# A change to a kernel

A Trainium2 kernel in raw Bass. Each change is traced through the code before it is run; then its result is given, and at the end why.

## The inputs

From the reference program:

~~~python
kernel_name = 'mk_hybrid_d2_jaxref_r8_8602c6'
~~~

The reference program's inputs, by name, type and shape:

~~~text
L0_attn_a_x: float32 [1, 2048, 128]
L0_attn_a_Wq: float32 [128, 512]
L0_attn_a_Wk: float32 [128, 512]
L0_attn_a_Wv: float32 [128, 128]
L0_attn_a_Wg: float32 [128, 128]
L0_attn_a_Wgk1: float32 [128, 16]
L0_attn_a_Wgk2: float32 [16, 512]
L0_attn_a_bgk2: float32 [512]
L0_attn_a_Wo: float32 [128, 128]
L0_attn_a_gnw: float32 [32]
L0_attn_b_Lambda: float32 [64]
L0_attn_b_log_dt: float32 [1]
L0_attn_b_B: float32 [64, 128]
L0_attn_b_C: float32 [128, 64]
L0_attn_b_D: float32 [128]
L0_ffn_w1_w: float32 [512, 128]
L0_ffn_w1_s: float32 [512]
L0_ffn_w2_w: float32 [512, 128]
L0_ffn_w2_s: float32 [512]
L0_ffn_h1_w: float32 [512, 512]
L0_ffn_h1_s: float32 [512]
L0_ffn_h2_w: float32 [512, 512]
L0_ffn_h2_s: float32 [512]
L0_ffn_w3_w: float32 [128, 512]
L0_ffn_w3_s: float32 [128]
L1_attn_a_W_dkv: float32 [128, 32]
L1_attn_a_W_uk: float32 [32, 512]
L1_attn_a_W_uv: float32 [32, 512]
L1_attn_a_W_dq: float32 [128, 64]
L1_attn_a_W_uq: float32 [64, 512]
L1_attn_a_W_qr: float32 [64, 256]
L1_attn_a_W_kr: float32 [128, 32]
L1_attn_a_W_out: float32 [512, 128]
L1_attn_a_idx_wq: float32 [128, 256]
L1_attn_a_idx_wk: float32 [128, 64]
L1_attn_a_idx_w: float32 [4]
L1_attn_a_raw_delta: float32 [16]
L1_attn_b_W_q: float32 [128, 128]
L1_attn_b_b_q: float32 [128]
L1_attn_b_W_k: float32 [128, 128]
L1_attn_b_b_k: float32 [128]
L1_attn_b_W_v: float32 [128, 128]
L1_attn_b_b_v: float32 [128]
L1_attn_b_W_o: float32 [128, 128]
L1_attn_b_b_o: float32 [128]
L1_ffn_w_gate: int32 [384, 128]
L1_ffn_w_up: int32 [384, 128]
L1_ffn_w_down: int32 [128, 384]
~~~

## The kernel

This version passes the check below. Parts that the changes do not touch are left out, as marked.

~~~python
from contextlib import ExitStack
import numpy as np
import concourse.bass as bass
from concourse import mybir
F32 = mybir.dt.float32
F32R = mybir.dt.float32r
I32 = mybir.dt.int32
U32 = mybir.dt.uint32
ALU = mybir.AluOpType
ACT = mybir.ActivationFunctionType
P = 128
T = 2048
C = 512
# ... lines 14 to 16 left out
LN0 = 2
# ... lines 18 to 22 left out
KTOP, LW = 96, 64
# ... lines 24 to 30 left out
WIN = LW + GQ
# ... lines 32 to 39 left out
NM2 = HID2 // P
LH, LDK = 16, 8
INT_SCALE = float(np.float32(1.0 / 127.0))
def shape_tables():
# ... lines 44 to 46 left out
    t["center"] = (np.eye(P) - 1.0 / P).astype(f32)
# ... lines 48 to 59 left out
    half = DR // 2
# ... lines 61 to 77 left out
    first = np.broadcast_to(x < LW, (P, WIN))
    t["score_mask"] = np.where(np.concatenate([own, near], 1), 0, NEG).astype(f32)
    t["score_mask_first"] = np.where(np.concatenate([own, first], 1), 0, NEG).astype(f32)
# ... lines 81 to 89 left out
class Steps:
# ... lines 91 to 97 left out
    def did(self, ins):
        self.k += 1
        ins.then_inc(self.sem, 1)
        self.eng.wait_ge(self.sem, self.base + self.loop + self.k)
def hybrid_kernel(nc, d, out):
    with ExitStack() as ctx:
# ... lines 104 to 112 left out
        xn = sb("xn", [P, T])
# ... lines 114 to 117 left out
        ident, center, mean_col = (load(n) for n in ("ident", "center", "mean_col"))
# ... lines 119 to 146 left out
        def part(*shape, parts=P):
# ... lines 148 to 163 left out
        eG = [part(GH, P) for _ in range(2)]
        qg = [part(GH, P) for _ in range(2)]
        emG, kI, kIT, AT = (part(GH, P) for _ in range(4))
        assert at[0] == ARENA_0
        gWq, gWk, Wm = part(GH * GDK), part(GH * GDK), part(GH, GDK)
        zb = [part(GH, P) for _ in range(2)]
        decay = [part(GH, P) for _ in range(2)]
        cum = [part(GH, P) for _ in range(2)]
        og_sig = part(C)
        vt = [part(P) for _ in range(2)]
        S, S_in = [part(P) for _ in range(2)], part(P)
# ... lines 175 to 178 left out
        gate = part(T)
# ... lines 180 to 192 left out
        o_sq = [part(C) for _ in range(2)]
        o_cols = [part(C // P * GH, GDV) for _ in range(2)]
        at[0] = ARENA_0 + 18 * 512
        o_sd = part(2, C // P * GH)
# ... lines 197 to 240 left out
        i_gated, i_sq, i_sd, i_gate = over("int_gated", [NM2, C]), over("int_sq", [C]), over("int_sd", [C]), over("int_gate", [2, C // 2])
# ... lines 242 to 244 left out
        i_part, lk = over("int_part", [C // 2]), over("lin_keys", [4, P])
        KV_sb, lv = over("lin_keys_x_values", [2 * P]), over("lin_keys_values", [4, 2 * P])
        qf, lq, rd = (place(n, early_offset + 4 * a, shape) for n, a, shape in (
# ... lines 248 to 250 left out
        gate_f, up_f, down_f = (w[:].bitcast(F32) for w in (gate_w, up_w, down_w))
# ... lines 252 to 276 left out
        ln_centered, ln_squared, ln_var, ln_sd, ln_diag, ln_inv, ln_applied = (
            sem("ln_" + n) for n in ("centered", "squared", "var", "sd", "diagonal", "inverse_spread", "applied"))
        dve_step, act_step, pool_step = sem("dve_step"), sem("act_step"), sem("pool_step")
        LOADS = {
            s_tab: ["ident", "center", "mean_col", "ones", "cols", "Wgk1", "Wgk2"],
# ... lines 282 to 298 left out
        (f_w, f_x_hi, f_x, f_up, f_silu, f_gated, f_gated_hi, f_a, f_hid, f_gelu, f_gelu_hi, f_lo, f_down) = (
            sem("ffn_" + n) for n in (
                "weights_rounded", "x_hi", "x_split", "up", "silu", "gated", "gated_hi", "gated_split", "hidden",
                "gelu", "gelu_hi", "gelu_split", "down"))
# ... lines 303 to 312 left out
            sem("index_" + n) for n in ("scores", "relu", "first_head", "head_added", "picked", "permuted", "ready"))
        fixed_rows = sem("fixed_rows")
        gathered = [[sem(f"gathered{b}_{g}") for g in range(NG)] for b in range(2)]
        q_loaded, a_q = sem("queries_loaded"), sem("queries_regrouped")
        v_loaded = [sem(f"local_values_loaded{b}") for b in range(2)]
        (a_gt, a_gts, a_s, a_max, a_exp_s, a_pt, a_pts, a_pv, a_rsum, a_pn, a_otc, a_y, a_x) = (
            sem("attn_" + n) for n in (
                "rows_turned", "rows_rotated", "scores", "max", "probs", "probs_turned",
                "probs_copied", "values", "sum_inverted", "probs_normed", "out_copied", "projected",
                "added"))
        (l_q, l_qr, l_qf, l_W, l_m, l_mc, l_den, l_rd, l_qn, l_y) = (
            sem("lin_" + n) for n in (
                "q", "q_relu", "q_features", "weights_ready", "merged", "merged_copied", "den",
                "den_inverse", "q_normed", "projected"))
        e_up, e_sig, e_a, e_down, e_x, e_kv, e_lk, e_lv, e_KVs, e_KV = (
            sem("tail_" + n) for n in (
                "up", "gate", "gated", "down", "added", "kv", "keys", "values", "keys_x_values",
                "keys_x_values_added"))
        (n_w, n_x_hi, n_x, n_up, n_silu, n_gated, n_gated_hi, n_a, n_down) = (
            sem("int_" + n) for n in ("weights_ready", "x_hi", "x_split", "up", "silu", "gated", "gated_hi",
                                      "gated_split", "down"))
        stored = sem("stored")
        ATTN_LAG = 4
        PICK_SLOTS = NG * NT - 13
# ... lines 337 to 343 stand in the diff
        def pieces_at(s):
            return [(c, s - s0) for c, s0 in PIECE_SLOT.items() if 0 <= s - s0 < NPIECE]
        def piece_ends_at(s):
            return pieces_at(s - 1)
# ... lines 348 to 376 stand in the diff
            return KTOP if i == 0 else i * P + P - LW
        def index_units(i):
            W = index_width(i)
            return [(s0, min(C, W - s0), h) for s0 in range(0, W, C) for h in range(NIH)]
        UNITS_BEFORE = [sum(len(index_units(k)) for k in range(i)) for i in range(NT + 1)]
        N_ROUNDS = JG // 8
        def heads_added(u):
            return u - (u + NIH - 1) // NIH
        SUMS = [[((i, "sum", u), w + 60) for u, (_, w, _) in enumerate(index_units(i))] for i in range(NT)] + [[]]
        PICKS = [[((i, "mask", 0), 190)] +
                 [((i, what, r), index_width(i) + 60) for r in range(N_ROUNDS) for what in ("max", "index", "drop")
                  if (what, r) != ("drop", N_ROUNDS - 1)] +
                 [((i, "turn", 0), 100), ((i, "rows", 0), 100)] for i in range(NT)]
        def cost(todo):
            return sum(c for _, c in todo)
        def spread(todo, first, last):
            run, total = 0, cost(todo)
            for step, c in todo:
                SLOT_STEPS[int(first + (last - first) * run / total) + (step[1] == "rows")].append(step)
                run += c
        SLOT_STEPS = [[] for _ in range(SLOTS)]
        spread(SUMS[FRONT], 0, 1)
        start, per_slot = 1, (cost(sum(SUMS[FRONT + 1:] + PICKS[FRONT:], []))) / (PICK_SLOTS - 1)
# ... lines 400 to 411 left out
        def regroups(s):
            i, at_ = divmod(s - ATTN_LAG, NG)
# ... lines 414 to 425 left out
        LNT, X_LIN = 4 * L_INT0, 4 * L_TOPK + 4
        LNF = LNT + 2 * len(GROUP_TILES)
        NORMS = ((L_GLA, 0), (L_GLA, 1), (L_FFN0, 0), (L_FFN0, 1), (L_SSM, 0), (L_FFN1, 0), (L_SSM, 1), (L_FFN1, 1),
                 (L_TOPK, 0), (L_TOPK, 1))
        SVC_ACT = {0: ("center", 2), 1: ("columns", 2), 2: ("gate", 1), 3: ("center", 3), 4: ("columns", 3),
                   5: ("squares", 0), 6: ("gate", 2), 8: ("center", 4), 9: ("columns", 4), 10: ("squares", 1),
                   11: ("gate", 3), 12: ("squares", 2), 13: ("center", 5), 14: ("columns", 5)}
# ... lines 433 to 442 left out
        def _(sp):
# ... lines 444 to 519 left out
            for s in range(SLOTS):
# ... lines 521 to 532 left out
                i, at_ = divmod(s - ATTN_LAG, NG)
# ... lines 534 to 545 left out
        def _(pool):
            steps = Steps(pool, pool_step)
# ... lines 548 to 550 left out
            def gla():
                def out_gate(c):
                    pool.wait_ge(g_gs, c + 1)
                    pool.tensor_tensor(chunk(gate, c), chunk(gate, c), og_sig, ALU.mult).then_inc(g_gate, 1)
# ... lines 555 to 563 left out
            def x_round(R, which=(0, 1)):
                k, r = HALVES[R]
                for u in which:
                    pool.wait_ge(ln_applied, LN0 + norm_index(k, r) + u + 1)
                    if R > 0:
                        pool.wait_ge(f_up, 8 * R)
                    pool.tensor_copy(x_hi[:, u, :], xn[:, (2 * r + u) * C:(2 * r + u + 1) * C]).then_inc(f_x_hi, 1)
# ... lines 571 to 606 left out
        def _(pe):
            def mm(out_, lhsT, rhs, start=True, stop=True, **kw):
                return pe.matmul(out_, lhsT, rhs, start=start, stop=stop, **kw)
            def norm_center(k, r, which=(0, 1)):
                for u in which:
                    n = norm_index(k, r) + u
                    pe.wait_ge(x_ready, n + 1)
                    pe.wait_ge(ln_applied, LN0 + n - 1)
                    mm(bank[4 + u], center[:], chunk(x, 2 * r + u)).then_inc(ln_centered, 1)
            def norm_var(k, r, which=(0, 1)):
                for u in which:
                    pe.wait_ge(ln_squared, norm_index(k, r) + u + 1)
                    mm(bank[6 + u], ones[:], chunk(xn, 2 * r + u)).then_inc(ln_var, 1)
            def center_chunk(n, o_):
                pe.wait_ge(x_ready, n + 1)
                mm(o_, center[:], chunk(x, n % 4)).then_inc(ln_centered, 1)
# ... lines 623 to 644 left out
            def gla():
                def merge_gates():
                    strip = P // GH
                    for h in range(GH):
                        rows_ = slice(h * strip, (h + 1) * strip)
                        mm(bank[h][:, 0:P], Wgk1[rows_, :], Wgk2[rows_, :], tile_position=(h * strip, 0)).then_inc(t_wm, 1)
                def logits(m, o_):
                    pe.wait_ge(ln_applied, LN0 + m * P // C + 1)
                    for h in range(GH):
                        last = mm(o_[:, h * P:h * P + P], Wm[:, h, :], xn[:, m * P:(m + 1) * P])
                    last.then_inc(g_z, 1)
                def out_gate(c, o_):
                    mm(o_, gWg[:], chunk(xn, c)).then_inc(g_og, 1)
                def keys(n):
                    tokens = xn[:, n * P:(n + 1) * P]
# ... lines 660 to 662 left out
                    mm(bank[2][:, 0:P], tokens, gWv[:]).then_inc(g_v, 1)
                    for h in range(GH):
                        last = mm(bank[1][:, h * P:h * P + P], gWk[:, h * GDK:(h + 1) * GDK], tokens)
                    last.then_inc(g_proj, 1)
                def queries(n):
                    tokens = xn[:, n * P:(n + 1) * P]
# ... lines 669 to 671 left out
                    for h in range(GH):
                        last = mm(bank[0][:, h * P:h * P + P], gWq[:, h * GDK:(h + 1) * GDK], tokens)
                    last.then_inc(g_proj, 1)
                def act_service_read(i):
                    name, c = SVC_ACT.get(i, ("", 0))
                    if name == "center":
# ... lines 678 to 684 left out
                def act_service(i):
                    name, c = SVC_ACT.get(i, ("", 0))
                    if name == "center":
# ... lines 688 to 694 left out
                def dve_service_read(i):
                    name, c = SVC_DVE.get(i, ("", 0))
                    if name == "spread":
                        pe.wait_ge(ln_applied, LN0 + c + 1)
# ... lines 699 to 710 left out
                def tile(i, u):
# ... lines 712 to 730 left out
                    if i == 0:
                        pe.wait_ge(g_ogx, 1)
                        pe.wait_ge(ln_applied, LN0 + 2)
# ... lines 734 to 746 left out
                    for h in range(GH):
                        mm(bank[3][GDV * h:GDV * h + GDV, 0:P], vt[u][:, GDV * h:GDV * h + GDV], AT[:, h, :],
                           stop=False, tile_position=(0, GDV * h), skip_group_check=True)
                    for half in range(2):
# ... lines 751 to 755 left out
                        for h in range(GH):
                            last = mm(bank[3][GDV * h:GDV * h + GDV, lo_:hi_], S[half][:, GDV * h:GDV * h + GDV],
                                      qg[u][:, h, lo_:hi_], start=False, stop=True, tile_position=(0, GDV * h),
                                      skip_group_check=True)
# ... lines 760 to 772 left out
                pe.wait_ge(ln_applied, LN0 + 1)
# ... lines 774 to 778 left out
            def ffn_up(R, j):
                u, m = divmod(j, NM)
# ... lines 781 to 796 left out
            def ffn_half(R):
# ... lines 798 to 855 left out
                if R < 3:
                    k, r = HALVES[R + 1]
                    for u in range(2):
                        ffn_up(R + 1, u)
                        pe.wait_ge(ln_applied, LN0 + norm_index(k, r) + u + 1)
# ... lines 861 to 868 left out
            def ssm_in(r):
                pe.wait_ge(s_ssm, N_SSM)
                for u in range(2):
                    pe.wait_ge(ln_applied, LN0 + norm_index(L_SSM, r) + u + 1)
                    mm(bank[4 + u][0:64, :], sBT[:], chunk(xn, 2 * r + u)).then_inc(ss_u, 1)
# ... lines 874 to 876 left out
            def merge_weights():
                pe.wait_ge(t_w, 64)
                pe.wait_ge(ln_applied, LN0 + norm_index(L_TOPK, 0) + 2)
# ... lines 880 to 898 left out
            def piece(c, k):
                name, o_, tokens = PIECES[k], piece_bank(c, k), xn[:, c * C:(c + 1) * C]
                if c < FRONT:
                    if NPIECE * c + k >= 4:
                        bank_released(*divmod(NPIECE * c + k - 4, NPIECE))
# ... lines 904 to 907 left out
                if name == "ik":
                    pe.wait_ge(ln_applied, LN0 + 4 * L_TOPK + c + 1)
                    last = mm(o_, Wik[:], tokens)
                elif name[:2] == "iq":
                    h = int(name[2])
                    last = mm(o_, Wiq[:, h * P:(h + 1) * P], tokens)
                elif name == "cq":
                    last = mm(o_[0:DCQ, :], Wdq[:], tokens)
                elif name == "raw":
                    last = mm(o_[0:ROW, :], Wkeys[:], tokens)
# ... lines 918 to 931 left out
            def topk_front():
# ... lines 933 to 939 left out
                pe.wait_ge(ln_applied, LN0 + 4 * L_TOPK + 4)
# ... lines 941 to 967 left out
            def index_turn(i):
# ... lines 969 to 973 left out
                for tq in range(4):
                    last = mm(turned_rows[JG * tq:JG * tq + JG, :], idx_f, ident[:, tq:P:4],
                              tile_position=(0, JG * tq), skip_group_check=True)
# ... lines 977 to 1010 left out
            def values(n):
# ... lines 1012 to 1017 left out
                mm(o_, Vloc[b][:, g, :], PTl[n % 2], True, False, skip_group_check=True)
                for j in range(4):
                    last = mm(o_[:, j * w:(j + 1) * w], G[b][:, g * 4 + j, 2 * DR:ROW],
                              PTg[n % 2][:, j * w:(j + 1) * w], False, True, skip_group_check=True)
                last.then_inc(a_pv, 1)
            def out_project(i):
                pe.wait_ge(a_otc, NG * (i + 1))
                for h in range(NH):
                    last = mm(score_bank(NG * i + NG - 1)[:, 3 * P:4 * P], Muv[:, h, :], OT[i % 2][:, h, :], h == 0, h == NH - 1,
                              skip_group_check=True)
# ... lines 1028 to 1053 left out
            def tail_released(g, k):
                (name, n), L = TAIL[g][k], 2 * g + TAIL[g][k][1]
                if name == "center":
                    pe.wait_ge(ln_applied, LN0 + LNT + L + 1)
                elif name == "var":
                    pe.wait_ge(ln_sd, LNT + L + 1)
                elif name == "unit":
                    pe.wait_ge(e_a, UNITS_OF[g] + n + 1)
                elif name == "down":
                    pe.wait_ge(e_x, g + 1)
                elif name == "kv":
                    pe.wait_ge(e_lv, KV_OF[g] + n + 1)
                elif name == "lq":
                    pe.wait_ge(l_qr, n + 1)
                else:
                    pe.wait_ge(e_KV, g + 1)
            def tail_step(g, k):
                (name, n), o_, L = TAIL[g][k], tail_bank(g, k), 2 * g + TAIL[g][k][1]
                tokens = tail_tokens(g, name, n)
                W, before = tokens.stop - tokens.start, TAIL_STEPS.index((g, k)) - 2
                if g == LASTG:
                    if k >= 4:
                        tail_released(g, k - 4)
                elif before >= 0:
                    tail_released(*TAIL_STEPS[before])
                else:
                    bank_released(NCH - 1, NPIECE + before)
                if name == "center":
                    if n == 0:
                        pe.wait_ge(a_x, sum(GROUP_TILES[g]))
                    else:
                        pe.wait_ge(e_x, g + 1)
                    mm(o_[:, 0:W], center[:], x[:, tokens]).then_inc(ln_centered, 1)
                elif name == "var":
# ... lines 1088 to 1108 stand in the diff
                    last.then_inc(e_kv, 1)
                elif name == "lq":
                    pe.wait_ge(ln_applied, LN0 + LNT + 2 * n + 2)
                    mm(o_, lWqT[:], xn[:, tokens]).then_inc(l_q, 1)
                else:
                    if g == LASTG:
                        pe.wait_ge(e_KV, NCH - 1)
                        mm(o_[:, 0:2 * P], ident[:], KV_sb, True, False, skip_group_check=True)
                    pe.wait_ge(e_lk, KV_OF[g] + 2)
                    for j in range(4):
                        for o2, w_, r_ in ((o_[:, 0:P], lv[:, j, P:2 * P], lk[:, j, :]), (o_[:, P:2 * P], lk[:, j, :], ones[:])):
                            last = mm(o2, w_, r_, g != LASTG and j == 0, j == 3, skip_group_check=True)
                    last.then_inc(e_KVs, 1)
            def last_chunk():
                pe.wait_ge(a_x, NT)
# ... lines 1124 to 1131 stand in the diff
                mm(bank[4], lWqT[:], xn[:, (NCH - 1) * C:NCH * C]).then_inc(l_q, 1)
            def last_stages():
                def den(c):
                    pe.wait_ge(l_qf, c + 1)
                    mm(bank[c], KVm[:, 1, :], chunk(qf, c)).then_inc(l_den, 1)
                def merge():
                    pe.wait_ge(l_qr, NCH)
                    mm(bank[4][:, 0:P], KVm[:, 0, :], lWoT[:]).then_inc(l_m, 1)
                def project(c):
                    if c == 0:
                        pe.wait_ge(l_mc, 1)
                    if c >= 2:
                        pe.wait_ge(x_ready, X_LIN + c - 1)
                    pe.wait_ge(l_qn, c + 1)
                    mm(bank[4 + c % 2], merged, chunk(qf, c)).then_inc(l_y, 1)
                def centered(c):
                    pe.wait_ge(x_ready, X_LIN + c + 1)
                    if c >= 2:
                        pe.wait_ge(l_rd, c - 1)
                    mm(bank[(6, 7, 0, 1)[c]], center[:], chunk(x, c)).then_inc(ln_centered, 1)
                def variance(c):
                    pe.wait_ge(ln_squared, LNF + c + 1)
                    if c < 2:
# ... lines 1155 to 1158 left out
                def unit(j):
                    c, m = divmod(j, NM2)
                    if j == 0:
                        pe.wait_ge(x_ready, X_LIN + NCH)
                    elif j == 1:
                        pe.wait_ge(ln_applied, LN0 + LNF + 2)
# ... lines 1165 to 1172 left out
                def down(c):
                    if c < 2:
                        pe.wait_ge(ln_applied, LN0 + LNF + c + 3)
                    else:
                        pe.wait_ge(x_ready, X_LIN + NCH + c - 1)
                    for kk in range(NM2):
                        pe.wait_ge(n_a, NM2 * c + kk + 1)
                        w, at_ = down_w[:, kk * P:kk * P + P], c % 2 * NM2 + kk
                        mm(bank[c % 2], w, a_hi[:, at_, :], kk == 0, False)
                        last = mm(bank[c % 2], w, a_lo[:, at_, :], False, kk == NM2 - 1)
# ... lines 1183 to 1199 left out
                unit(0)
                variance(3)
                for j in range(1, NCH * NM2):
                    unit(j)
                    if j % NM2 == 1 and j > NM2:
                        down(j // NM2 - 1)
                down(NCH - 1)
# ... lines 1207 to 1216 left out
        def _(act):
            steps = Steps(act, act_step)
            fn = nc.scalar.activation
            def center_square(n, o_):
# ... lines 1221 to 1223 left out
                fn(chunk(xn, n % 4), o_, ACT.Copy)
                fn(sq[:, n % 2, :], o_, ACT.Square).then_inc(ln_squared, 1)
            def inverse_columns(n, o_):
# ... lines 1227 to 1229 left out
                steps.did(fn(sd_col[:, n % 2, :], o_[:, 0:C // P], ACT.Ln, bias=eps_col))
                fn(sd_col[:, n % 2, :], sd_col[:, n % 2, :], ACT.Exp, scale=-0.5).then_inc(ln_sd, 1)
            def gla_rms(c, o_):
# ... lines 1233 to 1235 left out
                steps.did(fn(o_sd[:, c % 2, :], o_[:, 0:C // P * GH], ACT.Ln, bias=eps_col))
                fn(o_sd[:, c % 2, :], o_sd[:, c % 2, :], ACT.Exp, scale=-0.5).then_inc(g_rms, 1)
# ... lines 1238 to 1240 left out
            def gla_square(i):
                c, j = divmod(i, C // P)
# ... lines 1243 to 1246 left out
            def gla():
                def gate_log(m):
# ... lines 1249 to 1251 left out
                    steps.did(fn(decay[m % 2], zb[m % 2], ACT.Abs))
                    steps.did(fn(decay[m % 2], decay[m % 2], ACT.Exp, scale=-1.0))
                    fn(decay[m % 2], decay[m % 2], ACT.Ln, bias=one_col).then_inc(g_ln, 1)
                def out_gate(c, o_):
# ... lines 1256 to 1259 left out
                    fn(og_sig, o_, ACT.Exp, scale=-1.0).then_inc(g_ogx, 1)
                    act.wait_ge(g_ogx, c + 1)
                    steps.did(fn(og_sig, og_sig, ACT.Ln, bias=one_col))
                    fn(og_sig, og_sig, ACT.Exp, scale=-1.0).then_inc(g_gs, 1)
                def prepare(n, u):
# ... lines 1265 to 1268 left out
                    fn(eG[u], cum[u], ACT.Exp, scale=1.0 / 16)
                    fn(emG, cum[u], ACT.Exp, scale=-1.0 / 16).then_inc(g_exp, 1)
# ... lines 1271 to 1273 left out
                def service(i):
                    name, c = SVC_ACT.get(i, ("", 0))
                    if name == "center":
# ... lines 1277 to 1310 left out
            def norm_square(k, r, which=(0, 1)):
                for u in which:
                    act.wait_ge(ln_centered, norm_index(k, r) + u + 1)
                    fn(chunk(xn, 2 * r + u), bank[4 + u], ACT.Square).then_inc(ln_squared, 1)
            def norm_spread(k, r, which=(0, 1)):
                if (k, r) != (L_TOPK, 1) and which != (0,):
                    act.preload_act_table_set("natural_log_exp_and_others")
                for u in which:
                    act.wait_ge(ln_var, norm_index(k, r) + u + 1)
                    own = chunk(xn, 2 * r + u)
                    steps.did(fn(own, bank[6 + u], ACT.Ln, scale=1.0 / P, bias=eps_col))
                    fn(own, own, ACT.Exp, scale=-0.5).then_inc(ln_sd, 1)
            def ffn_half(R):
                for j in range(2 * NM):
# ... lines 1325 to 1327 left out
                    fn(f_silu_sb[:, j % 2, :], bank[2 * (j % 2)], ACT.Silu, scale=w1s[:, j % NM:j % NM + 1])\
# ... lines 1329 to 1338 left out
                if R == 0:
                    act.wait_ge(s_ssm, N_SSM)
                    fn(a_exp, lam[:], ACT.Exp)
                    fn(a_dt, log_dt[:], ACT.Exp).then_inc(ss_a, 1)
                    act.wait_ge(ss_a, 2)
                    fn(a_dec, a_neg, ACT.Exp, scale=-1.0).then_inc(ss_a, 1)
                act.preload_act_table_set("gelu_and_others")
                for q in range(4 * NM):
# ... lines 1347 to 1352 left out
                    fn(f_full[:, q % 4, :], bank[m], ACT.Gelu, scale=sc[:, m:m + 1]).then_inc(f_gelu, 1)
# ... lines 1354 to 1374 left out
            def piece(c, k):
                name, o_ = PIECES[k], piece_bank(c, k)
                at_, ring = slice(c * C, (c + 1) * C), slice(c % 2 * C, c % 2 * C + C)
# ... lines 1378 to 1388 left out
                elif name == "raw":
# ... lines 1390 to 1392 left out
                    steps.did(fn(raw[0:2 * DR, :], o_[0:2 * DR, :], ACT.Abs))
                elif name[:2] == "qp":
                    if name == "qp0":
                        act.wait_ge(t_rot, 4 * c)
                    steps.did(fn(mu[:, int(name[2]), :], o_, ACT.Abs))
# ... lines 1398 to 1406 left out
            def piece_exp(c, k):
                if softplus_of(c, k):
                    a = softplus_of(c, k)[0]
                    steps.did(fn(a, a, ACT.Exp, scale=-1.0))
# ... lines 1411 to 1440 left out
            def index_relu(i, k):
# ... lines 1442 to 1447 left out
                if h == 0:
# ... lines 1449 to 1451 left out
                    fn(I_s[:, i % 2, s0:s0 + w], relu[:, 0, 0:w], ACT.Copy, scale=iw[:, 0:1]).then_inc(i_first, 1)
# ... lines 1453 to 1462 left out
            def probs(n):
# ... lines 1464 to 1466 left out
                fn(Pr[n % 2], Sm[n % 2], ACT.Exp, scale=-1.0, bias=least[:, n % 2:n % 2 + 1],
                   accum_out=ssum[:, n % 2:n % 2 + 1]).then_inc(a_exp_s, 1)
            def probs_norm(n):
                b = n % 2
                act.wait_ge(a_exp_s, n + 1)
                steps.did(fn(rsum[:, b:b + 1], ssum[:, b:b + 1], ACT.Ln))
                fn(rsum[:, b:b + 1], rsum[:, b:b + 1], ACT.Exp, scale=-1.0).then_inc(a_rsum, 1)
                act.wait_ge(a_rsum, n + 1)
                fn(Pr[n % 2], Pr[n % 2], ACT.Copy, scale=rsum[:, n % 2:n % 2 + 1]).then_inc(a_pn, 1)
# ... lines 1476 to 1489 left out
            def topk():
# ... lines 1491 to 1516 left out
                        tail_gate(c, k)
                act.wait_ge(t_store_l, STORES_L * NCH)
                steps.leave(steps.k, 1)
            def tail_step(g, k):
                (name, n), o_, L = TAIL[g][k], tail_bank(g, k), 2 * g + TAIL[g][k][1]
                tokens = tail_tokens(g, name, n)
                W = tokens.stop - tokens.start
                if name == "center":
                    act.wait_ge(ln_centered, LNT + L + 1)
                    if L == 0:
                        act.wait_ge(t_rot, 4 * NCH)
                        act.wait_ge(t_store_q, STORES_Q * NCH)
                        act.wait_ge(t_store_g, STORES_Q * NCH)
                    else:
                        act.wait_ge(ln_var, LNT + L)
                    fn(i_sq[:, 0:W], o_[:, 0:W], ACT.Square).then_inc(ln_squared, 1)
                elif name == "var":
                    act.wait_ge(ln_var, LNT + L + 1)
                    if L >= 1:
                        act.wait_ge(ln_applied, LN0 + LNT + L)
                    steps.did(fn(i_sd[:, 0:W], o_[:, 0:W], ACT.Ln, scale=1.0 / P, bias=eps_col))
                    fn(i_sd[:, 0:W], i_sd[:, 0:W], ACT.Exp, scale=-0.5).then_inc(ln_sd, 1)
                elif name == "unit":
                    U = UNITS_OF[g] + n
# ... lines 1541 to 1556 stand in the diff
                if c >= 2:
                    act.wait_ge(l_qf, c - 1)
                fn(lq[:, c % 2, :], o_, ACT.Relu, bias=lbq[:]).then_inc(l_qr, 1)
            def last_chunk():
                for k in range(len(FINAL)):
                    tail_step(LASTG, k)
                    tail_log(LASTG, k)
                    tail_gate(LASTG, k)
                lin_queries(NCH - 1, bank[4])
            def last_stages():
                def den_inverse(c):
                    act.wait_ge(l_den, c + 1)
                    steps.did(fn(rd[:, c, :], bank[c], ACT.Ln, bias=eps_lin_col))
                    fn(rd[:, c, :], rd[:, c, :], ACT.Exp, scale=-1.0).then_inc(l_rd, 1)
                def square(c):
                    act.wait_ge(ln_centered, LNF + c + 1)
                    if c >= 2:
                        act.wait_ge(ln_var, LNF + c - 1)
                    fn(f_sq[:, c % 2, :], bank[(6, 7, 0, 1)[c]], ACT.Square).then_inc(ln_squared, 1)
                def spread_inverse(c):
                    act.wait_ge(ln_var, LNF + c + 1)
                    if c >= 2:
                        act.wait_ge(ln_applied, LN0 + LNF + c - 1)
                    steps.did(fn(f_sd[:, c % 2, :], bank[2 + c % 2], ACT.Ln, scale=1.0 / P, bias=eps_col))
                    fn(f_sd[:, c % 2, :], f_sd[:, c % 2, :], ACT.Exp, scale=-0.5).then_inc(ln_sd, 1)
                def x_round(c):
                    act.wait_ge(ln_applied, LN0 + LNF + c + 1)
                    if c >= 2:
                        act.wait_ge(n_up, NM2 * (c - 1))
                    fn(x_hi[:, c % 2, :], chunk(xn, c), ACT.Copy).then_inc(n_x_hi, 1)
                def gated_round(j):
                    c, m = divmod(j, NM2)
# ... lines 1589 to 1591 left out
                    fn(a_hi[:, c % 2 * NM2 + m, :], f_full[:, j % 4, :], ACT.Copy).then_inc(n_gated_hi, 1)
# ... lines 1593 to 1607 left out
                for j in range(NCH * NM2):
# ... lines 1609 to 1611 left out
                    fn(f_silu_sb[:, j % 2, :], bank[4 + 2 * (j % 2)], ACT.Silu, scale=INT_SCALE).then_inc(n_silu, 1)
                    if j >= 1:
                        gated_round(j - 1)
                    if j in (NM2, 2 * NM2):
                        x_round(j // NM2 + 1)
                gated_round(NCH * NM2 - 1)
# ... lines 1618 to 1621 left out
            steps.leave(steps.k, 1)
# ... lines 1623 to 1627 left out
        def _(dve):
            v = nc.vector
            steps = Steps(dve, dve_step)
            def diagonal(n):
# ... lines 1632 to 1634 left out
                v.tensor_tensor(inv_diag[:, n % 2, :].rearrange("p (j t) -> p j t", t=P),
                                ident[:].unsqueeze(1).to_broadcast([P, C // P, P]),
                                sd_col[:, n % 2, :].unsqueeze(2).to_broadcast([P, C // P, P]), ALU.mult)\
                    .then_inc(ln_diag, 1)
            def apply_inverse(n, o_):
                dve.wait_ge(ln_inv, n + 1)
                v.tensor_tensor(chunk(xn, n % 4), chunk(xn, n % 4), o_, ALU.mult).then_inc(ln_applied, 1)
            def gla_normed(c, o_):
                dve.wait_ge(g_ort, c + 1)
                v.tensor_tensor(chunk(oT, c), chunk(oT, c), o_, ALU.mult).then_inc(g_on, 1)
# ... lines 1645 to 1647 left out
            def gla_read_out(n):
                dve.wait_ge(g_osq, n + 1)
                dve.wait_ge(g_gate, n * P // C + 1)
                tokens = slice(n * P, (n + 1) * P)
                v.scalar_tensor_tensor(oT[:, tokens], bank[3][:, 0:P], gnw[:], gate[:, tokens], ALU.mult, ALU.mult)\
# ... lines 1653 to 1655 left out
            def gla():
# ... lines 1657 to 1660 left out
                def cumulate(m):
                    dve.wait_ge(g_ln, m + 1)
                    steps.did(v.scalar_tensor_tensor(decay[m % 2], zb[m % 2], 0.0, decay[m % 2], ALU.min, ALU.subtract))
                    if m >= 2:
                        dve.wait_ge(g_exp, m - 1)
                    v.tensor_tensor_scan(cum[m % 2].rearrange("p h t -> p (h t)"), scan_keep[:],
                                         decay[m % 2].rearrange("p h t -> p (h t)"), 0.0, ALU.mult, ALU.add).then_inc(g_G, 1)
                def scale_k(n):
                    dve.wait_ge(g_exp, n + 1)
                    dve.wait_ge(g_proj, 2 * n + 1)
                    v.tensor_tensor(kI, heads(bank[1]), emG, ALU.mult).then_inc(g_qk, 1)
                def scale_q(n, u):
                    dve.wait_ge(g_proj, 2 * n + 2)
                    v.scalar_tensor_tensor(qg[u], heads(bank[0]), GDK ** -0.5, eG[u], ALU.mult, ALU.mult)\
# ... lines 1675 to 1683 left out
                def tile(i, u):
# ... lines 1685 to 1687 left out
                    v.tensor_tensor(AT, heads(bank[5]), gla_mask[:].unsqueeze(1).to_broadcast([P, GH, P]),
                                    ALU.mult).then_inc(g_AT, 1)
# ... lines 1690 to 1696 left out
                    for half in range(2):
# ... lines 1698 to 1700 left out
                        steps.did(v.tensor_tensor(S_in, S[half], bank[6 + half][:, 0:P], ALU.add))
# ... lines 1702 to 1704 left out
                        v.tensor_tensor(heads(S[1 - half]), heads(S_in),
                                        eG[u][:, :, end:end + 1].to_broadcast([P, GH, GDV]), ALU.mult)\
# ... lines 1707 to 1735 left out
            def norm_apply(k, r, which=(0, 1)):
                for u in which:
                    dve.wait_ge(ln_sd, norm_index(k, r) + u + 1)
                    own = chunk(xn, 2 * r + u)
                    v.tensor_tensor(own, bank[4 + u], own, ALU.mult).then_inc(ln_applied, 1)
            def x_rest(R, which=(0, 1)):
                for u in which:
                    c = 2 * (R % 2) + u
                    dve.wait_ge(f_x_hi, 2 * R + u + 1)
                    v.tensor_tensor(x_lo[:, u, :], chunk(xn, c), x_hi[:, u, :], ALU.subtract).then_inc(f_x, 1)
# ... lines 1746 to 1751 left out
            def ffn_half(R):
# ... lines 1753 to 1755 left out
                for j in range(2 * NM):
# ... lines 1757 to 1762 left out
                    v.scalar_tensor_tensor(f_full[:, j % 4, :], bank[2 * (j % 2) + 1], w2s[:, m:m + 1],
                                           f_silu_sb[:, j % 2, :], ALU.mult, ALU.mult).then_inc(f_gated, 1)
# ... lines 1765 to 1804 left out
            def add_down(R, u):
                c = 2 * (R % 2) + u
                dve.wait_ge(f_down, 2 * R + u + 1)
                v.scalar_tensor_tensor(chunk(x, c), bank[6 + u], w3s[:], chunk(x, c), ALU.mult, ALU.add).then_inc(x_ready, 1)
            def ssm_decay():
                dve.wait_ge(ss_a, 1)
                v.tensor_tensor(a_neg, a_exp, a_dt, ALU.mult).then_inc(ss_a, 1)
                steps.did(v.memset(keep, 1.0))
                dve.wait_ge(ss_a, 3)
                steps.did(v.tensor_scalar(keep, keep, a_dec, None, ALU.mult))
            def ssm_scan(c):
# ... lines 1816 to 1818 left out
                v.tensor_tensor_scan(chunk(states, c), keep, bank[4 + c % 2][0:64, :],
                                     states[:, c * C - 1:c * C] if c else 0.0, ALU.mult, ALU.add).then_inc(ss_x, 1)
            def ssm_direct(c):
                steps.did(v.scalar_tensor_tensor(chunk(x, c), chunk(xn, c), sD[:], chunk(x, c), ALU.mult, ALU.add))
# ... lines 1823 to 1825 left out
            def piece_end(c, k):
                name, o_ = PIECES[k], piece_bank(c, k)
                at_, ring = slice(c * C, (c + 1) * C), slice(c % 2 * C, c % 2 * C + C)
# ... lines 1829 to 1843 left out
            def keys_rotate(c):
                at_ = slice(c * C, (c + 1) * C)
                dve.wait_ge(t_rawd, c + 1)
                dve.wait_ge(t_krope, 16 * (c + 1))
                v.tensor_tensor(KL[0:2 * DR, at_], raw[0:2 * DR, :], key_rope, ALU.mult).then_inc(t_kl, 1)
            def queries_rotate(c, half):
                which, b = divmod(half, 2)
# ... lines 1851 to 1857 left out
                v.tensor_tensor(rot_tmp[:, 0, :], mu[:, 0, :], f0, ALU.mult)
                steps.did(v.tensor_tensor(rot_tmp[:, 1, :], mu[:, 1, :], f1, ALU.mult))
                v.tensor_tensor(rot[:, half, :], rot_tmp[:, 0, :], rot_tmp[:, 1, :], op).then_inc(t_rot, 1)
                dve.wait_ge(t_rot, 4 * c + half + 1)
            def topk_front():
# ... lines 1863 to 1890 left out
                steps.leave(steps.k, 1)
            def pick(i, what, k):
                W = index_width(i)
                sc = I_s[:, i % 2, 0:W]
                best = top8[:, 8 * (k % N_ROUNDS):8 * (k % N_ROUNDS) + 8]
                if what == "sum":
# ... lines 1897 to 1906 left out
                    v.scalar_tensor_tensor(s_, r_, iw[:, h:h + 1], s_, ALU.mult, ALU.add).then_inc(i_used, 1)
                elif what == "mask":
                    dve.wait_ge(i_used, heads_added(UNITS_BEFORE[i + 1]))
                    if i == 0:
                        steps.did(v.tensor_tensor(sc, sc, index_mask_first[:], ALU.add))
                    else:
                        steps.did(v.tensor_tensor(sc[:, W - P:W], sc[:, W - P:W], index_mask[:], ALU.add))
                elif what == "max":
                    steps.did(v.max(best, sc))
                elif what == "index":
                    steps.did(v.max_index(idx_u[:, 8 * k:8 * k + 8], best, sc))
                elif what == "drop":
                    steps.did(v.match_replace(sc, best, sc, TAKEN))
# ... lines 1920 to 1927 left out
            def rows_rotate(n):
# ... lines 1929 to 1931 left out
                v.tensor_tensor(GT[n % 2].rearrange("r (j p) -> r j p", j=4), bank[2][0:ROW, :].rearrange("r (j p) -> r j p", j=4),
                                rank_rope[:].unsqueeze(1).to_broadcast([ROW, 4, P]), ALU.mult).then_inc(a_gts, 1)
            def row_max(n):
# ... lines 1935 to 1940 left out
                v.tensor_tensor_reduce(out=Sm[b], in0=score_bank(n)[:, 0:KEYS], in1=mask[:], scale=-SCALE,
# ... lines 1942 to 1947 left out
            def topk():
# ... lines 1949 to 1952 left out
                    if 0 <= n - 3 < GROUPS and (n - 3) % NG == NG - 1:
                        add_tile((n - 3) // NG)
                    todo = list(SLOT_STEPS[s])
                    while todo and todo[0][1] != "sum":
                        pick(*todo.pop(0))
                    if 0 <= n < GROUPS:
                        row_max(n)
                    for step in todo:
                        pick(*step)
                    for c, k in piece_ends_at(s):
                        piece_end(c, k)
                        if PIECES[k] == "qp0":
                            keys_rotate(c)
                    for c, half in turns_at(s):
                        queries_rotate(c, half)
                    for c, k in tail_at(s - 1):
                        tail_step(c, k)
                steps.leave(steps.k, 1)
            def tail_step(g, k):
                (name, n), o_, L = TAIL[g][k], tail_bank(g, k), 2 * g + TAIL[g][k][1]
                tokens = tail_tokens(g, name, n)
                W = tokens.stop - tokens.start
                if name == "var":
# ... lines 1976 to 1990 stand in the diff
                    v.scalar_tensor_tensor(x[:, tokens], o_[:, 0:W], INT_SCALE, x[:, tokens], ALU.mult, ALU.add).then_inc(e_x, 1)
                elif name == "kv":
                    K = KV_OF[g] + n
                    dve.wait_ge(e_kv, K + 1)
                    dve.wait_ge(e_KVs, K // 2)
                    both = lv[:, 2 * n:2 * n + 2, :]
                    v.tensor_tensor(both, o_.rearrange("p (j a) -> p j a", j=2), lbkv[:].unsqueeze(1).to_broadcast([P, 2, 2 * P]),
                                    ALU.add).then_inc(e_lv, 1)
                    dve.wait_ge(e_lv, K + 1)
                    for j in range(2):
                        at_ = tokens.start // P + j
                        last = v.tensor_scalar(lk[:, 2 * n + j, :], lv[:, 2 * n + j, 0:P], 0.0, decay_col[:, at_:at_ + 1],
                                               ALU.max, ALU.mult)
                    last.then_inc(e_lk, 1)
                elif name == "KV" and g < LASTG:
                    dve.wait_ge(e_KVs, g + 1)
                    if g == 0:
                        v.tensor_copy(KV_sb, o_[:, 0:2 * P]).then_inc(e_KV, 1)
                    else:
                        dve.wait_ge(e_KV, g)
                        v.tensor_tensor(KV_sb, KV_sb, o_[:, 0:2 * P], ALU.add).then_inc(e_KV, 1)
                elif name == "lq":
                    lin_queries(n)
            def lin_queries(c):
# ... lines 2015 to 2017 left out
                v.tensor_tensor(qf[:, c * C:(c + 1) * C], lq[:, c % 2, :], decay_row[:, c * C:(c + 1) * C],
                                ALU.mult).then_inc(l_qf, 1)
            def last_chunk():
                for k in range(len(FINAL)):
                    tail_step(LASTG, k)
                dve.wait_ge(e_KVs, NCH)
                v.tensor_tensor(KVm, tail_bank(LASTG, len(FINAL) - 1)[:, 0:2 * P].rearrange("p (a e) -> p a e", a=2),
                                same_head[:].unsqueeze(1).to_broadcast([P, 2, P]), ALU.mult).then_inc(l_W, 1)
                lin_queries(NCH - 1)
            def last_stages():
                def q_norm(c):
                    dve.wait_ge(l_rd, c + 1)
                    v.tensor_tensor(chunk(qf, c), chunk(qf, c), rd[:, c, :], ALU.mult).then_inc(l_qn, 1)
# ... lines 2031 to 2034 left out
                def normalize(c):
                    dve.wait_ge(ln_sd, LNF + c + 1)
                    v.tensor_tensor(chunk(xn, c), bank[(6, 7, 0, 1)[c]], f_sd[:, c % 2, :], ALU.mult).then_inc(ln_applied, 1)
                def x_rest(c):
                    dve.wait_ge(n_x_hi, c + 1)
                    v.tensor_tensor(x_lo[:, c % 2, :], chunk(xn, c), x_hi[:, c % 2, :], ALU.subtract).then_inc(n_x, 1)
                def gated_rest(j):
                    c, m = divmod(j, NM2)
                    dve.wait_ge(n_gated_hi, j + 1)
                    at_ = c % 2 * NM2 + m
                    v.tensor_tensor(a_lo[:, at_, :], f_full[:, j % 4, :], a_hi[:, at_, :], ALU.subtract).then_inc(n_a, 1)
                def add_down(c):
                    dve.wait_ge(n_down, c + 1)
                    v.scalar_tensor_tensor(chunk(x, c), bank[c % 2], INT_SCALE, chunk(x, c), ALU.mult, ALU.add)\
# ... lines 2049 to 2063 left out
                for j in range(NCH * NM2):
# ... lines 2065 to 2067 left out
                    v.scalar_tensor_tensor(f_full[:, j % 4, :], bank[5 + 2 * (j % 2)], INT_SCALE, f_silu_sb[:, j % 2, :],
                                           ALU.mult, ALU.mult).then_inc(n_gated, 1)
                    if j >= 1:
                        gated_rest(j - 1)
                    if j in (NM2, 2 * NM2):
                        x_rest(j // NM2 + 1)
                    if j % NM2 == 2 and j > NM2:
                        add_down(j // NM2 - 1)
                gated_rest(NCH * NM2 - 1)
                add_down(NCH - 1)
            v.engine_nop().then_inc(ln_applied, LN0)
# ... lines 2079 to 2083 left out
            steps.leave(steps.k, 1)
# ... lines 2085 to 2112 left out
    half = DR // 2
# ... lines 2114 to 2143 left out
~~~

## The check

Each version is built for the chip and then run in the instruction-level simulator with its race detector on. The run must end, and the outputs must be finite and agree with the reference within bounds. A version can fail by a data race, a semaphore race, a deadlock, NaN or inf, wrong values, a read of memory that it has not written, or a refusal by the build. The simulator fills memory that was never written with NaN and refuses most reads of bytes that still belong to an earlier tile. The race detector takes semaphore waits and drains, with what follows from them, as order. Queue order serves between TensorE's matmuls and transposes, except in the row-tile case below; on another engine it does not order a compute instruction's write after an earlier compute instruction's read, whatever the distance. It also counts as data races, when nothing orders them, two engines on one PSUM bank and 32-partition quadrant, reads included; two matmuls from different row tiles of one tiling mode into one bank and quadrant; and two Pool instructions in which different Q7 cores both read or both write the same 16 partitions, the cores being counted from each operand's start partition. A wait on an engine's compute instruction covers its earlier compute instructions. Most reads of SBUF or PSUM bytes last written under another tensor's name are refused, padding included.

## Change 1, to the kernel above

~~~diff
--- before.py
+++ after.py
@@ -337,7 +337,7 @@
         SLOTS = NG * NT + ATTN_LAG + 4
         PIECES = ("ik", "iq0", "iq1", "iq2", "iq3", "cq", "raw", "qp0", "qp1", "rows", "ql0", "ql1")
         NPIECE = len(PIECES)
-        TAIL_SLOT = {0: 52, 1: 75, 2: 103, 3: 122}
+        TAIL_SLOT = {0: 52, 1: 75, 2: 100, 3: 119, 4: 128}
         PIECE_SLOT = {2: 5, 3: 30}
         def piece_bank(c, k):
             return bank[(NPIECE * c + k) % 4] if c < FRONT else bank[(3, 5)[k % 2]]
@@ -348,29 +348,33 @@
         def turns_at(s):
             return [(c, s - s0 - NPIECE) for c, s0 in PIECE_SLOT.items() if 0 <= s - s0 - NPIECE < 4]
         UNITS, HALF = 2 * NM2, C // 2
-        GROUP_TILES = ((0, 4), (4, 4), (8, 4), (12, 2), (14, 2))
+        GROUP_TILES = ((0, 4), (4, 4), (8, 4), (12, 2), (14, 1), (15, 1))
         LASTG = len(GROUP_TILES) - 1
         WHOLE = (("center", 0), ("var", 0), *(("unit", u) for u in range(UNITS)), ("down", 0), ("center", 1), ("var", 1),
                  ("kv", 0), ("kv", 1), ("KV", 0))
-        NEXT = (("center", 0), ("var", 0), ("unit", 0), ("unit", 1), ("unit", 2), ("lq", 0), ("down", 0), ("lq", 1),
-                ("center", 1), ("var", 1), ("lq", 2))
-        FINAL = (("kv", 0), ("center", 0), ("var", 0), ("unit", 0), ("unit", 1), ("unit", 2), ("down", 0), ("center", 1),
-                 ("var", 1), ("kv", 1), ("KV", 0))
-        TAIL = (WHOLE, WHOLE, WHOLE, NEXT, FINAL)
-        TAIL_AT = ((0, 1, 3, 4, 5, 6, 7, 8, 10, 12, 13, 15, 16, 18),) * 3 + ((0, 1, 3, 4, 5, 6, 7, 8, 9, 10, 12),)
+        ONCE = (("center", 0), ("var", 0), *(("unit", u) for u in range(NM2)))
+        NEXT = (*ONCE, ("lq", 0), ("down", 0), ("center", 1), ("var", 1))
+        THEN = (*ONCE, ("lq", 1), ("down", 0), ("lq", 2), ("center", 1), ("var", 1))
+        FINAL = (("kv", 0), *ONCE, ("down", 0), ("center", 1), ("var", 1), ("kv", 1), ("KV", 0))
+        TAIL = (WHOLE, WHOLE, WHOLE, NEXT, THEN, FINAL)
+        TAIL_AT = ((0, 1, 3, 4, 5, 6, 7, 8, 10, 12, 13, 15, 16, 18),) * 3 + ((0, 1, 2, 3, 4, 5, 6, 7, 8), (0, 1, 2, 3, 4, 5, 5, 6, 6, 7))
         TAIL_STEPS = [(g, k) for g, todo in enumerate(TAIL) for k in range(len(todo))]
-        UNITS_OF = (0, UNITS, 2 * UNITS, 3 * UNITS, 3 * UNITS + NM2)
-        KV_OF = (0, 2, 4, None, 6)
+        UNITS_OF = (0, UNITS, 2 * UNITS, 3 * UNITS, 3 * UNITS + NM2, 3 * UNITS + 2 * NM2)
+        KV_OF = (0, 2, 4, None, None, 6)
         def tail_at(s):
             return [(g, k) for g, s0 in TAIL_SLOT.items() for k, at_ in enumerate(TAIL_AT[g]) if s == s0 + at_]
         def tail_bank(g, k):
             return bank[k % 4] if g == LASTG else bank[(3, 5)[TAIL_STEPS.index((g, k)) % 2]]
+        def unit_at(g, n):
+            W = GROUP_TILES[g][1] * P
+            m, part = divmod(n, max(W // HALF, 1))
+            return m, slice(part * HALF, part * HALF + min(W, HALF)), min(W, HALF)
         def tail_tokens(g, name, n):
             t0, nt = GROUP_TILES[g]
             if name == "lq":
                 return slice(n * C, (n + 1) * C)
             if name == "kv":
-                first = (LASTG - 1 if g == LASTG else g)
+                first = (LASTG - 2 if g == LASTG else g)
                 t0, nt = GROUP_TILES[first][0] + 2 * n, 2
             return slice(t0 * P, (t0 + nt) * P)
         def index_width(i):
@@ -1088,21 +1092,21 @@
                     pe.wait_ge(ln_squared, LNT + L + 1)
                     mm(o_[:, 0:W], ones[:], i_sq[:, 0:W]).then_inc(ln_var, 1)
                 elif name == "unit":
-                    m, half = divmod(n, W // HALF)
-                    some = xn[:, tokens.start + half * HALF:tokens.start + (half + 1) * HALF]
+                    m, part_, w = unit_at(g, n)
+                    some = xn[:, tokens.start + part_.start:tokens.start + part_.stop]
                     if n == 0:
                         pe.wait_ge(n_w, 3)
                         pe.wait_ge(ln_applied, LN0 + LNT + 2 * g + 1)
-                    mm(o_[:, 0:HALF], gate_f[:, m * P:m * P + P], some, skip_group_check=True)
-                    mm(o_[:, HALF:C], up_f[:, m * P:m * P + P], some, skip_group_check=True).then_inc(e_up, 1)
+                    mm(o_[:, 0:w], gate_f[:, m * P:m * P + P], some, skip_group_check=True)
+                    mm(o_[:, HALF:HALF + w], up_f[:, m * P:m * P + P], some, skip_group_check=True).then_inc(e_up, 1)
                 elif name == "down":
-                    pe.wait_ge(e_a, UNITS_OF[g] + NM2 * W // HALF)
+                    pe.wait_ge(e_a, UNITS_OF[g] + NM2 * max(W // HALF, 1))
                     for kk in range(NM2):
                         last = mm(o_[:, 0:W], down_f[:, kk * P:kk * P + P], i_gated[:, kk, 0:W], kk == 0, kk == NM2 - 1)
                     last.then_inc(e_down, 1)
                 elif name == "kv":
                     pe.wait_ge(s_lin, N_LIN)
-                    pe.wait_ge(ln_applied, LN0 + LNT + 2 * (g - 1 if (g, n) == (LASTG, 0) else g) + 2)
+                    pe.wait_ge(ln_applied, LN0 + LNT + 2 * (g - 2 if (g, n) == (LASTG, 0) else g) + 2)
                     for j in range(2):
                         last = mm(o_[:, 2 * P * j:2 * P * (j + 1)], xn[:, tokens.start + j * P:tokens.start + (j + 1) * P],
                                   lWkvT[:], skip_group_check=True)
@@ -1124,8 +1128,8 @@
                 pe.wait_ge(a_gts, GROUPS)
                 pe.wait_ge(i_relu, UNITS_BEFORE[NT])
                 pe.wait_ge(i_idx, NT)
-                tail_released(LASTG - 1, len(NEXT) - 2)
-                tail_released(LASTG - 1, len(NEXT) - 1)
+                tail_released(LASTG - 1, len(THEN) - 2)
+                tail_released(LASTG - 1, len(THEN) - 1)
                 for k in range(len(FINAL)):
                     tail_step(LASTG, k)
                 pe.wait_ge(ln_applied, LN0 + LNT + 2 * LASTG + 2)
@@ -1541,16 +1545,17 @@
                     act.wait_ge(e_up, U + 1)
                     if U >= 2:
                         act.wait_ge(e_a, U - 1)
-                    steps.did(fn(i_gate[:, n % 2, :], o_[:, 0:HALF], ACT.Exp, scale=-INT_SCALE))
+                    w = unit_at(g, n)[2]
+                    steps.did(fn(i_gate[:, n % 2, 0:w], o_[:, 0:w], ACT.Exp, scale=-INT_SCALE))
                 elif name == "lq":
                     lin_queries(n, o_)
             def tail_log(g, k):
                 if TAIL[g][k][0] == "unit":
-                    e = i_gate[:, TAIL[g][k][1] % 2, :]
+                    e = i_gate[:, TAIL[g][k][1] % 2, 0:unit_at(g, TAIL[g][k][1])[2]]
                     steps.did(fn(e, e, ACT.Ln, bias=one_col))
             def tail_gate(g, k):
                 if TAIL[g][k][0] == "unit":
-                    e = i_gate[:, TAIL[g][k][1] % 2, :]
+                    e = i_gate[:, TAIL[g][k][1] % 2, 0:unit_at(g, TAIL[g][k][1])[2]]
                     fn(e, e, ACT.Exp, scale=-1.0).then_inc(e_sig, 1)
             def lin_queries(c, o_):
                 act.wait_ge(l_q, c + 1)
@@ -1976,15 +1981,15 @@
                     dve.wait_ge(ln_sd, LNT + L + 1)
                     v.tensor_tensor(xn[:, tokens], tail_bank(g, k - 1)[:, 0:W], i_sd[:, 0:W], ALU.mult).then_inc(ln_applied, 1)
                 elif name == "unit":
-                    m, half = divmod(n, W // HALF)
+                    m, part_, w = unit_at(g, n)
                     dve.wait_ge(e_sig, UNITS_OF[g] + n + 1)
                     if n == 0:
                         dve.wait_ge(e_down, g)
                     if n >= 1:
                         dve.wait_ge(e_a, UNITS_OF[g] + n)
-                    e = i_gate[:, n % 2, :]
-                    steps.did(v.scalar_tensor_tensor(i_part, o_[:, 0:HALF], INT_SCALE, e, ALU.mult, ALU.mult))
-                    v.scalar_tensor_tensor(i_gated[:, m, half * HALF:(half + 1) * HALF], o_[:, HALF:C], INT_SCALE, i_part,
+                    e = i_gate[:, n % 2, 0:w]
+                    steps.did(v.scalar_tensor_tensor(i_part[:, 0:w], o_[:, 0:w], INT_SCALE, e, ALU.mult, ALU.mult))
+                    v.scalar_tensor_tensor(i_gated[:, m, part_], o_[:, HALF:HALF + w], INT_SCALE, i_part[:, 0:w],
                                            ALU.mult, ALU.mult).then_inc(e_a, 1)
                 elif name == "down":
                     dve.wait_ge(e_down, g + 1)
~~~

### Trace

1. The hunks, in order.
 - `TAIL_SLOT`: group 2 moves from 103 to 100, group 3 from 122 to 119, and a group 4 is added at 128.
 - Tables: `GROUP_TILES` goes from five groups to six, with (14,2) split into (14,1) and (15,1), so `LASTG` is 5. `TAIL`, `TAIL_AT`, `UNITS_OF`, `KV_OF` and the new `unit_at` follow.
 - PE: unit widths, the "down" count, and the "kv" wait (`g - 2`).
 - PE `last_chunk`: released steps now come from `THEN`.
 - ACT: `i_gate` widths in step, log and gate.
 - DVE: `i_part`, `i_gated` and bank widths for units.

2. Constants. `ident[:, tq:P:4]` gives 32 columns for each of four `tq`. `values` reads `G[b][:, g * 4 + j, ...]`, four columns a group, so NG = 32/4 = 8. NT is T/P = 16, so GROUPS is 128. `SLOTS = NG * NT + ATTN_LAG + 4` is 136, and the slots are 0 to 135. The old unit order, three units for W = 256 with HALF = 256, gives NM2 = 3.

3. Do the new widths agree across engines? For W = 512, `unit_at` gives part = n % 2 and w = 256. For W = 256, the divisor is 1 and w = 256. For W = 128, `max(128 // 256, 1)` is 1, m = n, the slice is 0:128 and w = 128. PE writes `o_[:, 0:128]` and `o_[:, 256:384]`; ACT reads `o_[:, 0:w]`; DVE reads both and writes `i_gated[:, m, 0:128]`; "down" reads `i_gated[:, kk, 0:W]` with W = 128. The same bytes are written and read.

4. Counts for units. `UNITS_OF` is (0, 6, 12, 18, 21, 24). Groups 3, 4 and 5 have three units each. "down" for group 4 waits `e_a` ≥ 21 + 3 = 24, which is its third unit. The final group waits for 27. These are met.

5. Keys and values in the last group. `first = LASTG - 2` is 3, so t0 = 12 + 2n: tiles 12 and 13 for n = 0, then 14 and 15. The wait for n = 0 is `LNT + 2 * 3 + 2`, the second norm of group 3; for n = 1 it is `LNT + 12`, covering groups 4 and 5. `KV_OF[5]` is 6, so `e_lk` ≥ 8 and `e_KV` ≥ 3 match three running sums. Sound as far as it goes.

6. Queries: "lq" 0 sits in `NEXT`, 1 and 2 in `THEN`. Their token waits are norms of groups 0, 1 and 2. The order of c on PE, ACT and DVE stays 0, 1, 2, and the last chunk does 3. `lq` and `qf` lie over early memory whose layout lines are left out; "lq" 0 now comes at slot 124 instead of 128. What lay there cannot be judged.

7. Do all tail steps run on every engine? Group 3 runs at 119 to 127: nine entries for nine steps. `THEN` has 5 + 5 = 10 steps, and `TAIL_AT[4]` has ten entries ending in 7. With slot 128, step (4, 9), which is ("var", 1), falls at slot 135, the last slot.

8. DVE runs one slot later: `for c, k in tail_at(s - 1): tail_step(c, k)`. Step (4, 9) needs s = 136. The loop's header is left out, but its body has `todo = list(SLOT_STEPS[s])`, and `SLOT_STEPS = [[] for _ in range(SLOTS)]` has indices 0 to 135. SP's loop is `for s in range(SLOTS)`. Before the change, the last step was at 122 + 12 = 134, which DVE reached at 135, an exact fit. Now (4, 9) is past the end of DVE's loop, and no hunk widens it.

9. What depends on it? DVE's "var" step is the one with `v.tensor_tensor(xn[:, tokens], ...).then_inc(ln_applied, 1)`. For (4, 9), L = 2 * 4 + 1 = 9. In PE's `last_chunk`, `tail_released(LASTG - 1, len(THEN) - 2)` is ("center", 1) of group 4, hence `pe.wait_ge(ln_applied, LN0 + LNT + 10)`. DVE has given only LNT + 9 there. Its next increment is in `last_chunk`: `tail_step(5, 0)` is "kv", which waits `e_kv` ≥ 7, and PE issues that matmul only after the wait just named. PE and DVE stop for good.

10. A second question is the earlier start of group 2. PE's ("center", 0) at slot 100 waits `pe.wait_ge(a_x, sum(GROUP_TILES[g]))`, which is 8 + 4 = 12 tiles. DVE adds tile 11 when `n - 3` = 95, so n = 98. SP and `regroups` use `s - ATTN_LAG`; if DVE's n is the same (its line is left out), that is slot 102.

11. Is tile 11 possible without later PE work? Before `add_tile(11)`, DVE runs `row_max(97)` in slot 101, which needs scores that PE issues for group 97, and the tile needs `out_project(11)`. With n = s - 4, PE at slot 100 is at group 96, so both probably lie behind the blocked wait. The old slot 103 was one after 102; group 1 at 75 is after tile 7's slot 70, and group 3 at 119 is after tile 13's 118. Group 4 at 128 is after tile 14's 126. Only group 2 breaks that pattern, three slots early. PE's placement of these calls is left out, so how far PE runs ahead is not settled, but this would be a stall met still earlier.

12. Does the second stall correct step 9? If slot 100 did pass, step 9 still holds, since it rests on the list length and the printed `tail_at(s - 1)`. Lines 400 to 411 are left out and could in principle extend `SLOT_STEPS`; nothing printed says so.

13. Remaining places. Bank alternation through `TAIL_STEPS.index((g, k)) % 2` and the release two steps back follow slot order: group 2 ends at 118, before 119, and group 3 at 127, before 128. Two steps in one slot (5, 5 and 6, 6) use opposite banks. DVE's `e_down ≥ g` before `i_gated` is reused still guards the previous group. `LNF = LNT + 2 * len(GROUP_TILES)` moves with the count. No fault arises here.

14. Weighing. The data widths and counts agree. The schedule does not: PE at slot 100 probably waits for a tile that DVE adds at slot 102, and DVE never issues the last norm of group 4 because it needs slot 136 of 136 slots numbered from 0. Either one ends with PE and DVE waiting on each other. The forecast is a deadlock.

Verdict before the run: it deadlocks (chance of passing: 8 in 100).

### Result

The version deadlocked.

~~~text
DeadlockException: Deadlock detected!
simulate(): machine quiescent with 13 timeline(s) still parked — deadlock:
  Core 0: DVE waits for PE, PE waits for DVE.
  The program has branches, so an instruction said to be still to come may never run.
  Core 0: DVE is stuck at I-15171 (EventSemaphore, just before kernel.py:1937): attn_rows_turned (Sem213) is 98 and must be >= 99. PE I-7455 (Matmult, kernel.py:992) would add 1, but comes 7 instructions after I-7446, where PE is stuck; 29 more instructions would add to it.
  Core 0: PE is stuck at I-7446 (Matmult, kernel.py:613): attn_added (Sem225) is 11 and must be >= 12. DVE I-15185 (TensorTensor, kernel.py:1952) would add 1, but comes 10 instructions after I-15171, where DVE is stuck; 4 more instructions would add to it.
  Core 0: ACT is stuck at I-11782 (EventSemaphore, just before kernel.py:1536): ln_centered (Sem109) is 24 and must be >= 25. PE I-7446 (Matmult, kernel.py:613) would add 1, but PE is stuck at it; 11 more instructions would add to it.
  Core 0: SP is stuck at I-366 (DMACopy, kernel.py:500): attn_values (Sem220) is 95 and must be >= 96. PE I-7469 (Matmult, kernel.py:613) would add 1, but comes 18 instructions after I-7446, where PE is stuck; 32 more instructions would add to it.
  Core 0: PL is stuck at I-2053 (RegisterMove, just before kernel.py:602): attn_values (S
~~~

## Trying a fix

Steps 10 and 11 found the reported stall: slot 100's center matmul needs attn_added 12 and PE holds 11, while DVE's rows_rotate needs attn_rows_turned 99, 7 PE instructions later. The same patch mends step 9's overrun: (4, 9) must sit at slot 134, not 135.

~~~diff
--- before.py
+++ after.py
@@ -338,5 +338,5 @@
         PIECES = ("ik", "iq0", "iq1", "iq2", "iq3", "cq", "raw", "qp0", "qp1", "rows", "ql0", "ql1")
         NPIECE = len(PIECES)
-        TAIL_SLOT = {0: 52, 1: 75, 2: 100, 3: 119, 4: 128}
+        TAIL_SLOT = {0: 52, 1: 75, 2: 103, 3: 119, 4: 127}
         PIECE_SLOT = {2: 5, 3: 30}
         def piece_bank(c, k):
@@ -358,5 +358,6 @@
         FINAL = (("kv", 0), *ONCE, ("down", 0), ("center", 1), ("var", 1), ("kv", 1), ("KV", 0))
         TAIL = (WHOLE, WHOLE, WHOLE, NEXT, THEN, FINAL)
-        TAIL_AT = ((0, 1, 3, 4, 5, 6, 7, 8, 10, 12, 13, 15, 16, 18),) * 3 + ((0, 1, 2, 3, 4, 5, 6, 7, 8), (0, 1, 2, 3, 4, 5, 5, 6, 6, 7))
+        TAIL_AT = ((0, 1, 3, 4, 5, 6, 7, 8, 10, 12, 13, 15, 16, 18),) * 2 + (
+            (0, 1, 2, 3, 4, 5, 6, 7, 8, 10, 11, 12, 13, 15), (0, 1, 2, 3, 4, 5, 5, 6, 7), (0, 1, 2, 3, 4, 5, 5, 6, 6, 7))
         TAIL_STEPS = [(g, k) for g, todo in enumerate(TAIL) for k in range(len(todo))]
         UNITS_OF = (0, UNITS, 2 * UNITS, 3 * UNITS, 3 * UNITS + NM2, 3 * UNITS + 2 * NM2)
~~~

Group 2 starts at 103, after tile 11's likely slot 102, and ends at 118; group 3 runs 119 to 126; group 4 runs 127 to 134, so DVE reaches its last norm at slot 135. Order and banks stay in sequence. The risk is steps that follow their DVE producer by one slot, as the change already has in groups 3 and 4, and the earlier "lq" 0 over memory with left-out layout. Passing is more likely than not. Chance of passing: 66 in 100.

The patched version passed the check.

The run confirms that the patched tables end without deadlock, race or wrong value; the patched version was not run on a chip. The stall is cured, with no wait added. Group 2's start goes back to 103, so that part of the change is given up; its steps are packed to end at 118. The move of group 4 to 127 was not tested alone, so step 9's overrun is not proven by a run.

## Why change 1 failed

The rule that decides is in the code: a blocking wait must not stand in its engine's queue ahead of work that the wait's own producer needs. Before the change, slot 103 protected group 2, lying just after the likely slot 102 of tile 11.

A second rule comes from the printed `tail_at(s - 1)`: if DVE's loop, whose header is left out, ends with slot 135 of the 136 `SLOTS`, no tail step in which DVE has work may sit later than slot 134, which the old 122 + 12 just met.

The Trainium skill, on its page "Debugging Trainium Hangs", lists an unsatisfiable set of semaphore waits as a cause of hangs, so a chip would hang too.

The trace in hindsight. Steps 10 and 11 decided it, and they hold. The message settles their doubt about how far PE runs ahead: not far enough. Step 11 named group 97's scores as DVE's need; the wait reported is the one on turned rows, with the same circle. The printed message does not tell whether those scores also lay behind PE's wait.

Those steps rested on left-out lines for n and for PE's placement. Steps 8 and 9 also rest on DVE's left-out loop header, and their fault was not reached, since the first stall came earlier. The patched version does not have it: its last offset is 7 from 127, so 134, and DVE reaches it at 135.

To carry over. When a software-pipelined step is moved to an earlier slot, compute the slot in which another engine produces what each of its waits needs, and check that this production needs nothing queued behind that wait. Check also that a consumer running one slot later still fits the loop.
